# A change to a kernel

A Trainium2 kernel in raw Bass. Each change is traced through the code before it is run; then its result is given, and at the end why.

## The inputs

From the reference program:

~~~python
kernel_name = 'mk_audio_tower_d1_tok_audfeat1024_r4_ddba73'
~~~

The reference program's inputs, by name, type and shape:

~~~text
x: float32 [16, 256, 128]
L0_tok_W: float32 [256, 640]
L0_tok_b: float32 [256]
L0_tok_gamma: float32 [256]
L0_tok_beta: float32 [256]
L0_tok_running_mean: float32 [256]
L0_tok_running_var: float32 [256]
L0_attn_Wq: float32 [256, 256]
L0_attn_Wk: float32 [256, 256]
L0_attn_Wv: float32 [256, 256]
L0_attn_Wo: float32 [256, 256]
L0_attn_bo: float32 [256]
L0_attn_rel_emb: float32 [32, 16]
L0_ffn_w_gate: float32 [768, 256]
L0_ffn_w_up: float32 [768, 256]
L0_ffn_w_down: float32 [256, 768]
~~~

## The kernel

This version passes the check below. Parts that the changes do not touch are left out, as marked.

~~~python
import itertools
import math
from contextlib import ExitStack
import numpy as np
import concourse.bass as bass
from concourse import mybir
F32, F16, BF16 = mybir.dt.float32, mybir.dt.float16, mybir.dt.bfloat16
I16, U16, I32 = mybir.dt.int16, mybir.dt.uint16, mybir.dt.int32
ALU = mybir.AluOpType
ACT = mybir.ActivationFunctionType
X = mybir.AxisListType.X
ABSMAX = bass.bass_isa.ReduceOp.absmax
B, T, D = 16, 256, 128
CTX = 5
N = T - CTX + 1
TT = N // 2
C = 256
H, DH = 16, 16
KT = C // 128
NP = 256
G = 4
INNER, MT = 768, 6
BUCKETS, MAXDIST = 32, 128
LINE = TT - 1 + N
MASKED = -3.0e38
EPS = 1e-5
QMAX, WQMAX, BLOCK = 32767.0, 7.0, 32
FLOOR = 1e-12
CH, UW = 8, 3 * 2 * N
P1_ROWS, P2_ROWS = 65, 66
TWO_ONES = float(np.ones(2, np.float16).view(np.float32)[0])
W_CONV, W_Q, W_K, W_V, W_O, W_GATE, W_UP, W_DOWN = range(8)
def bucket_onehot():
    n = np.arange(-(TT - 1), N)
    large = BUCKETS // 2 + (np.log(np.maximum(n, 1) / (BUCKETS // 2)) / math.log(MAXDIST / (BUCKETS // 2))
                            * (BUCKETS - BUCKETS // 2)).astype(np.int64)
    bucket = np.where(n < BUCKETS // 2, n, np.minimum(large, BUCKETS - 1))
    hot = ((np.arange(BUCKETS)[:, None] == bucket[None, :]) & (n >= 0)[None, :]).astype(np.float32)
    return np.concatenate([hot, hot[:, ::-1]], axis=1)
def audio_tower(nc, x, cw, cb, gamma, beta, rmean, rvar, wq, wk, wv, wo, bo, rel, wg, wu, wd, hot, out):
    with ExitStack() as ctx:
        def sb(name, shape, dt=F32, scope=None):
            return (scope or ctx).enter_context(nc.sbuf_tensor(name, shape, dt))
        def sem(name):
            return ctx.enter_context(nc.semaphore(name))
        ps = ctx.enter_context(nc.psum_tensor("ps", [128, 8, 512], F32))
        line_t = nc.dram_tensor("line_t", (H, LINE), F32)
        line_n = nc.dram_tensor("line_n", (H, LINE), BF16)
        res = nc.dram_tensor("res", (B, TT, 2 * C), F32)
        up_raw = nc.dram_tensor("up_raw", (CH, 2, 128, UW), F32)
        identf = sb("identf", [128, 128])
        x2t = sb("x2t", [128, B, KT, N])
        wscale = sb("wscale", [128, 8])
        winv = sb("winv", [128, 8])
        wgT = sb("wgT", [128, 2, KT, INNER], F16)
        wuT = sb("wuT", [128, 2, KT, INNER], F16)
        wdT = sb("wdT", [128, 2, MT, C], F16)
        amax_x = sb("amax_x", [128, B])
        names = """nhalf_set w_loaded ff_in var_in rstd_out ffT_ps ff_hi ff_lo consts wamax wall wpow winv_s wdq_s wdq_i wdq_w wT_ps wT_hi wT_lo wabs lines_ps lines_sb
            lines_dram bias_in anti_r antib_r flipT_ps flipN_ps biasT_r biasN_r vec_ready cbx_r vec_in ident pool_init dve_init act_init
            x_in xT_ps xh_r xl_r conv_ps relu_r v1_r h_r hb_r bns_r mv_r ve_r rstd_r nb_r xn_r
            xnT_ps xnh_r xnl_r q_ps k_ps v_ps qh_r ql_r kh_r kl_r va_r stack_in
            p1_ps mx_r mT_ps mneg_r mneg_in p2_ps sb_r exp_r pv_ps osb_r oT_ps rc_r on_r onT_ps onh_r onl_r
            wo_ps h2_r spilled bns2_r mv2_r ve2_r rstd2_r nb2_r nm2_r nm_r xn2_r x2T_ps x2_r ax_r
            xi_r xqh_r xq_r ag_r ared par sc_r ap_r ao_r oq_r oh_r ol_r""".split()
        names += [n + str(i) for n in "g_ps g_r u_ps raw_r raw_out raw_in gq_r sig_r sq_r p_r au_r uq_r g2_r o_r".split()
                  for i in range(2)]
        names += [n + str(i) for n in "dn_ps h_in y_r y_out".split() for i in range(4)]
        S = {n: sem(n) for n in names}
        def wait(eng, name, count):
            if isinstance(count, int) and count <= 0:
                return
            eng.wait_ge(S[name], count)
        def from_zero(eng, end, body):
            body(0)
            with eng.Fori(1, end) as i:
                body(i)
        def unregistered(eng, b):
            if not isinstance(b, int):
                eng.wait_ge(S["ident"], 2)
        def valued(eng, count):
            return count if isinstance(count, int) else eng.compute_val(count)
        pa = ctx.enter_context(ExitStack())
        def sba(name, shape, dt=F32):
            return sb(name, shape, dt, pa)
        identb = sba("identb", [128, 128], BF16)
# ... lines 87 to 90 left out
        biasN = sba("biasN", [128, H, N], BF16)
# ... lines 92 to 97 left out
        va = [sba(f"va{i}", [128, 2, H, 32]) for i in range(2)]
        qh, ql, kh, kl = (sba(n, [128, 2, NP], F16) for n in ("qh", "ql", "kh", "kl"))
        mneg = sba("mneg", [H, NP], F16)
# ... lines 101 to 104 left out
        FF, NB = MT * C, MT * C // BLOCK
# ... lines 106 to 111 left out
        flipN = sb("flipN", [128, H, N], BF16, pw)
        anti = sb("anti", [128, TT], F32, pw)
        antib = sb("antib", [128, TT], BF16, pw)
# ... lines 115 to 127 left out
        rstd_line = nc.dram_tensor("rstd_line", (C,), F32)
        def bcast(v):
            return bass.AP(v.tensor, v.offset, [[0, 128], [1, C]])
        def ff_view(i):
            return ff_n[:, i, :].rearrange("p (m c) -> p m c", m=MT if i < 2 else 2)
# ... lines 133 to 144 left out
        banks = [blocks[i:i + 4] for i in range(0, len(blocks), 4)]
        ff_banks = [ff_blocks[i:i + 4] for i in range(0, len(ff_blocks), 4)]
        def bank_dst(group, part):
            n = len(group)
            _, w, k, m, _ = group[0]
            cols = w.shape[3]
            flat = w[:, part, :, :].rearrange("p k c -> p (k c)")
            at = k * cols + m * 128
            return flat[:, at:at + n * 128], n
        def heads(km, i):
            if i < 2:
                return sq_n[:, i, km // 2, :].rearrange("p (s m r) -> p m r s", s=8, m=2)[:, km % 2]
            return sq_n[:, i, km // 2, km % 2 * 128:km % 2 * 128 + 128]
        def square(w, part, km, i):
            cols = w[:, part, km // 2, km % 2 * 128:km % 2 * 128 + 128]
            return cols.rearrange("p (r s) -> p r s", s=8) if i < 2 else cols
        def power(dve, cols, nth):
            dve.wait_ge(S["wall"], nth)
            nc.vector.tensor_scalar(wal[:, cols], wal[:, cols], 1e-30, None, ALU.max).then_inc(S["wpow"], 1)
            dve.wait_ge(S["wpow"], 3 * nth - 2)
            nc.vector.tensor_scalar(wal[:, cols].bitcast(I32), wal[:, cols].bitcast(I32), 0x7F800000, None,
                                    ALU.bitwise_and).then_inc(S["wpow"], 1)
            dve.wait_ge(S["wpow"], 3 * nth - 1)
            nc.vector.tensor_scalar(wscale[:, cols], wal[:, cols], 1.0 / 64, None, ALU.mult).then_inc(S["wpow"], 1)
            dve.wait_ge(S["wpow"], 3 * nth)
            nc.vector.reciprocal(winv[:, cols], wscale[:, cols]).then_inc(S["winv_s"], 1)
        def bias_terms(pool):
            done = itertools.count(1)
            def step(ins):
                ins.then_inc(S["cbx_r"], 1)
                pool.wait_ge(S["cbx_r"], next(done))
# ... lines 176 to 184 left out
        CBX = 2 + 1 + 3 * 3 - 1
        with nc.Block() as block:
            @block.sync
            def _(sp):
                sp.dma_start(hot_s[:], hot).then_inc(S["consts"], 16)
                sp.dma_start(rel_s[:], rel).then_inc(S["consts"], 16)
                sp.dma_start(cw_n[:], cw.rearrange("(o p) k -> p o k", p=128)).then_inc(S["w_loaded"], 16)
                for i, w in enumerate(sq_dram):
                    sp.dma_start(sq_n[:, i], w.rearrange("(k p) c -> p k c", p=128)).then_inc(S["w_loaded"], 16)
                sp.wait_ge(S["lines_sb"], 4)
                sp.dma_start(line_t.ap(), lt_s[:]).then_inc(S["lines_dram"], 16)
                sp.dma_start(line_n.ap(), ln_s[:]).then_inc(S["lines_dram"], 16)
                sp.wait_ge(S["lines_dram"], 32)
                sp.dma_start(flipT[0:TT], bass.AP(line_t, 0, [[1, TT], [LINE, H], [1, N]])).then_inc(S["bias_in"], 16)
                sp.dma_start(flipN[0:TT], bass.AP(line_n, 0, [[1, TT], [LINE, H], [1, N]])).then_inc(S["bias_in"], 16)
# ... lines 200 to 226 left out
            def _(dve):
# ... lines 228 to 249 left out
                for t in (qh, ql, kh, kl):
                    nc.vector.memset(t[:, :, N:NP], 0.0).then_inc(S["dve_init"], 1)
                nc.vector.memset(mneg[:, N:NP], 0.0).then_inc(S["dve_init"], 1)
                dve.wait_ge(S["ident"], 2)
                nc.vector.tensor_copy(identb[:], identf[:]).then_inc(S["dve_init"], 1)
                dve.wait_ge(S["anti_r"], 2)
                nc.vector.tensor_copy(antib[:], anti[:]).then_inc(S["antib_r"], 1)
                power(dve, slice(0, 5), 1)
                dve.wait_ge(S["winv_s"], 1)
# ... lines 259 to 261 left out
                for j, group in enumerate(banks):
# ... lines 263 to 266 left out
                    nc.vector.scalar_tensor_tensor(lo, ps[:, 2 + j, 0:128 * n], winv[:, col:col + 1], hi,
                                                   ALU.mult, ALU.subtract).then_inc(S["wT_lo"], 1)
                for i, w in enumerate((wqT, wkT, wvT, woT)):
                    dve.wait_ge(S["wT_hi"], len(banks) + 4 * i + 4)
                    for km in range(2 * KT):
                        nc.vector.scalar_tensor_tensor(square(w, 1, km, i), heads(km, i), winv[:, 1 + i:2 + i],
                                                       square(w, 0, km, i), ALU.mult, ALU.subtract
                                                       ).then_inc(S["wT_lo"], 1)
                for i in range(H // 2):
                    dve.wait_ge(S["flipN_ps"], i + 1)
                    nc.vector.tensor_copy(biasN[0:TT, 2 * i:2 * i + 2].rearrange("p h n -> p (h n)"),
                                          ps[0:TT, i % 2, 0:2 * N]).then_inc(S["biasN_r"], 1)
            @block.scalar
            def _(act):
                act.dma_start(var[:], rvar.rearrange("(p k) -> p k", p=128)).then_inc(S["var_in"], 16)
                for i, v in enumerate(vec_dram):
                    dst = bc[:, i, :] if i < 4 else vec[:, i - 4, :]
                    act.dma_start(dst, bcast(v)).then_inc(S["vec_in"], 16)
                act.wait_ge(S["vec_ready"], 2)
                act.dma_start(rstd_line.ap().rearrange("(p k) -> p k", p=128), var[:]).then_inc(S["rstd_out"], 16)
# ... lines 287 to 299 left out
                for i in range(H // 2):
                    act.wait_ge(S["flipT_ps"], i + 1)
                    nc.scalar.activation(biasT[0:TT, 2 * i:2 * i + 2].rearrange("p h n -> p (h n)"),
                                         ps[0:TT, 6 + i % 2, 0:2 * N], ACT.Copy).then_inc(S["biasT_r"], 1)
            @block.tensor
            def _(pe):
                pe.wait_ge(S["consts"], 32)
                for i in range(2):
                    nc.tensor.matmul(ps[0:H, i, 0:LINE], rel_s[:], hot_s[:, i * LINE:(i + 1) * LINE],
                                     start=True, stop=True).then_inc(S["lines_ps"], 1)
                pe.wait_ge(S["ident"], 2)
                pe.wait_ge(S["w_loaded"], 80)
                for j, group in enumerate(banks):
                    for n, g in enumerate(group):
                        last = nc.tensor.transpose(ps[:, 2 + j, n * 128:(n + 1) * 128], g[0], identf[:])
                    last.then_inc(S["wT_ps"], 1)
                pe.wait_ge(S["bias_in"], 32)
                pe.wait_ge(S["antib_r"], 1)
                pe.wait_ge(S["lines_sb"], 4)
                for i in range(H // 2):
                    pair = slice(2 * i, 2 * i + 2)
                    if i >= 2:
                        pe.wait_ge(S["biasT_r"], i - 1)
                        pe.wait_ge(S["biasN_r"], i - 1)
                    nc.tensor.matmul(ps[0:TT, 6 + i % 2, 0:2 * N], anti[0:TT], flipT[0:TT, pair], start=True, stop=True
                                     ).then_inc(S["flipT_ps"], 1)
                    nc.tensor.matmul(ps[0:TT, i % 2, 0:2 * N], antib[0:TT], flipN[0:TT, pair], start=True, stop=True
                                     ).then_inc(S["flipN_ps"], 1)
        pw.close()
        xin = sba("xin", [128, 2, D])
        xh, xl = sba("xh", [128, T], F16), sba("xl", [128, T], F16)
        h = sba("h", [128, 2, C])
        hall = sba("hall", [128, B, 2 * C])
        bns, bns2 = sba("bns", [128, 2, 6]), sba("bns2", [128, 2, 6])
        mv, mv2 = sba("mv", [128, 2, 2]), sba("mv2", [128, 2, 2])
        ve, ve2 = sba("ve", [128, 2]), sba("ve2", [128, 2])
        rstd, rstd2 = sba("rstd", [128, 2]), sba("rstd2", [128, 2])
        nb, nb2 = sba("nb", [128, 2]), sba("nb2", [128, 2])
        xn, xn2 = sba("xn", [128, 2, C]), sba("xn2", [128, 2, C])
        xnh, xnl = sba("xnh", [128, KT, N], F16), sba("xnl", [128, KT, N], F16)
        mx = sba("mx", [128, 2, H])
        sbr = sba("sbr", [128, 4, 2 * N])
        pt = sba("pt", [128, 2, 3, 2 * N])
        osb = sba("osb", [128, G, N])
        rc = sba("rc", [128, 2, H])
        on = sba("on", [128, 2, C])
        onh, onl = sba("onh", [128, KT, N], F16), sba("onl", [128, KT, N], F16)
        OB, MB = 4, 6
        def pieces(kind, off, first, end):
            return [(kind, off, n) for n in range(first, end)]
        P2, P1 = pieces("P2", 0, 0, 12), pieces("P1", 1, 0, 12)
        PE_ORDER = [P2[0], ("k", 1, 0), ("k", 1, 1), P2[1], ("conv", 2, 0), ("PV", -1, 3), P2[2], P2[3],
                    ("conv", 2, 1), P2[4], ("conv", 2, 2), P2[5], ("OT0", -1, 0), ("conv", 2, 3), ("conv", 2, 4),
                    ("PV", 0, 0), P1[0], ("OT1", -1, 0), P1[1], ("conv", 2, 5), P1[2], P1[3],
                    ("onT", -1, 0), P1[4], ("v", 1, 0), P1[5], P1[6], ("wo", -1, 0), P1[7],
                    ("wo", -1, 1), P1[8], ("v", 1, 1), P1[9], P1[10], ("xT", 3, 0), P1[11], ("PV", 0, 1), ("xnT", 2, 0),
                    P2[6], P2[7], P2[8], ("mT", 1, 0), ("q", 2, 0), P2[9], ("x2T", -1, 0), P2[10], ("q", 2, 1),
                    P2[11], ("PV", 0, 2)]
        DVE_ORDER = [P2[0], P2[1], ("kl", 1), P2[2], P2[3], P2[4], P2[5], ("on", -1, 0), P1[0], ("on", -1, 1),
                     P1[1], P1[2], P1[3], P1[4], ("onl", -1), P1[5], P1[6],
                     ("stats", 2), P1[7], ("h2", -1), P1[8], P1[9], ("stats2", -1), P1[10], ("xl", 3), P1[11],
                     ("xnl", 2), P2[6], P2[7], P2[8], P2[9], P2[10], ("ql", 2), P2[11]]
        ACT_ORDER = [P2[0], ("kh", 1), P2[1], ("osb", -1, 3), P2[2], P2[3], P2[4], P2[5], ("osb", 0, 0),
                     ("relu", 2), ("onh", -1), ("xn", 2), ("va", 1), ("xh", 3), ("xnh", 2), ("osb", 0, 1), ("xn2", -1),
                     P2[6], ("mneg", 1), P2[7], P2[8], ("x2", -1), P2[9], ("qh", 2), P2[10], ("osb", 0, 2), P2[11]]
        FF_BANKS = len(ff_banks)
        FF_DVE = {(-2, ("stats", 2)): [("ffabs", 0), ("ffdq", 0, 0)],
                  (-2, ("xnl", 2)): [("ffdq", 0, 1)], (-1, ("kl", 1)): [("ffdq", 0, 2), ("ffpow", 0)]}
        FF_ACT = {(-1, ("relu", 2)): [("ffhi", 0, j) for j in range(6)],
                  (-1, ("xn", 2)): [("ffhi", 0, j) for j in range(6, FF_BANKS - 1)],
                  (-1, ("va", 1)): [("ffhi", 0, FF_BANKS - 1)]}
        for c in range(12):
            FF_DVE[B - 1, P2[c]] = [("ax", c - B + 1)]
        for c, at in zip(range(12, B), (("on", -1, 1), ("onl", -1), ("h2", -1), ("stats2", -1))):
            FF_DVE[B, at] = [("ax", c - B)]
        FF_PE = {(-1, P1[2]): [("ffT", 0, 0), ("ffT", 0, 1)]}
        for j in range(FF_BANKS):
            FF_DVE[-1, P1[j + 2]] = [("fflo", 0, j)]
            if j >= 2:
                FF_PE[-1, P1[j + 2]] = [("ffT", 0, j)]
        def step_order(order, ff, b):
            if not isinstance(b, int):
                return order
            todo = []
            for st in order:
                if runs(b, st[1]):
                    todo += [st] + ff.get((b, st), [])
            return todo
        MISC = [[("conv", "relu_r", 1, 1, 2), ("v", "va_r", 1, 1, 1), ("xnT", "xnl_r", 1, 1, 2),
# ... lines 389 to 394 left out
        PIECES = [st for st in PE_ORDER if st[0] in ("P1", "P2")]
        score_bank = {(kind, n): i % 4 for i, (kind, off, n) in enumerate(PIECES)}
        def runs(b, off):
            return not isinstance(b, int) or 0 <= b + off < B
        def misc_free(pe, stage, b):
            r, i = misc_at[stage]
            i -= 1
            for back in range(5):
                while i >= 0:
                    _, name, per, n, off = MISC[r][i]
                    if runs(b - back if isinstance(b, int) else b, off):
                        return wait(pe, name, per * (b - back + off) + n)
                    i -= 1
                i += len(MISC[r])
        def score_free(pe, st, b):
            i = PIECES.index(st) - 4
            for back in range(5):
                while i >= 0:
                    kind, off, n = PIECES[i]
                    if runs(b - back if isinstance(b, int) else b, off):
                        return wait(pe, "sb_r" if kind == "P2" else "mx_r", 12 * (b - back + off) + n + 1)
                    i -= 4
                i += len(PIECES)
        def piece_heads(n):
            g, j = n // 3, n % 3
            if j == 2:
                return range(4 * g, 4 * g + 4), TT
            return range(4 * g + 2 * j, 4 * g + 2 * j + 2), N
        def three(out_ap, pairs):
            todo = []
            for (ah, al), (bh, bl) in pairs:
                todo += [(ah, bh), (al, bh), (ah, bl)]
            for i, (a, w) in enumerate(todo):
                last = nc.tensor.matmul(out_ap, a, w, start=(i == 0), stop=(i == len(todo) - 1))
            return last
        def pe_step(pe, b, par):
            odd = 1 - par
            for st in step_order(PE_ORDER, FF_PE, b):
# ... lines 433 to 436 left out
                if name == "ffT":
                    wait(pe, "wdq_w", part // (FF_BANKS // 3) + 1)
                    wait(pe, "ff_lo", part - 1)
                    for n, g in enumerate(ff_banks[part]):
                        last = nc.tensor.transpose(ps[:, OB + part % 2, n * 128:(n + 1) * 128], g[0], identf[:])
                    last.then_inc(S["ffT_ps"], 1)
                elif name == "xT":
                    wait(pe, "x_in", 16 * (c + 1))
                    misc_free(pe, name, b)
                    nc.tensor.transpose(bank[:, 0:128], xin[:, 0], identf[:])
                    nc.tensor.transpose(bank[:, 128:256], xin[:, 1], identf[:]).then_inc(S["xT_ps"], 1)
                elif name == "conv":
                    if part == 0:
# ... lines 450 to 484 left out
                    todo += [(w[:, 1, k, cols], xnh[:, k]) for k in range(KT)]
                    for i, (a, v) in enumerate(todo):
                        last = nc.tensor.matmul(bank[:, part * N:(part + 1) * N], a, v, start=(i == 0),
                                                stop=(i == 5))
                    if part == 1:
                        last.then_inc(S[name + "_ps"], 1)
                elif name == "v":
                    if part == 0:
                        misc_free(pe, name, b)
                    rows = slice(part * TT, (part + 1) * TT)
                    last = three(bank[0:TT, part * C:(part + 1) * C],
                                 [((xnh[:, k, rows], xnl[:, k, rows]), (wvT[:, 0, k], wvT[:, 1, k]))
                                  for k in range(KT)])
                    if part == 1:
                        last.then_inc(S["v_ps"], 1)
                elif name == "P1":
                    if part == 0:
                        wait(pe, "stack_in", 96 * (c + 1))
                    score_free(pe, st, b)
                    heads, w = piece_heads(part)
                    qt = slice(0, TT) if w == TT else slice(TT, N)
                    dst = ps[0:TT, score_bank[name, part], 0:2 * N]
                    nc.tensor.matmul(dst, identb[0:TT, 0:TT], biasN[0:TT, heads[0]:heads[-1] + 1, N - w:N],
                                     start=True, stop=True)
                    for n, hd in enumerate(heads):
                        last = nc.tensor.matmul(dst[:, n * w:(n + 1) * w], qS[odd][0:P1_ROWS, hd, qt],
                                                kS[odd][0:P1_ROWS, hd, 0:w], start=False, stop=True,
                                                skip_group_check=True)
                    last.then_inc(S["p1_ps"], 1)
                elif name == "mT":
                    wait(pe, "mx_r", 12 * (c + 1))
                    misc_free(pe, name, b)
                    for t in range(2):
                        last = nc.tensor.matmul(bank[0:H, t * TT:(t + 1) * TT], mx[0:TT, t, :], identf[0:TT, 0:TT],
                                                start=True, stop=True)
                    last.then_inc(S["mT_ps"], 1)
                elif name == "P2":
                    if part == 0:
                        wait(pe, "mneg_in", 16 * (c + 1))
                    score_free(pe, st, b)
                    heads, w = piece_heads(part)
                    kt = slice(TT, N) if w == TT else slice(0, TT)
                    for n, hd in enumerate(heads):
                        last = nc.tensor.matmul(ps[0:TT, score_bank[name, part], n * w:(n + 1) * w],
                                                kS[par][0:P2_ROWS, hd, kt], qS[par][0:P2_ROWS, hd, N - w:N],
                                                start=True, stop=True)
                    last.then_inc(S["p2_ps"], 1)
                elif name == "PV":
                    g, vc = part, va[odd if off else par]
                    if isinstance(c, int) and c == 0:
                        wait(pe, "ff_lo", FF_BANKS)
                    wait(pe, "exp_r", 12 * c + 3 * (g + 1))
                    wait(pe, "va_r", c + 1)
                    wait(pe, "osb_r", 4 * c + g - 1)
                    p = pt[0:TT, g % 2]
                    for i in range(4):
                        nc.tensor.matmul(ps[32 * i:32 * i + 32, OB + g % 2, 0:N], vc[0:TT, 0, 4 * g + i, :],
                                         p[:, i // 2, (i % 2) * N:(i % 2) * N + N], start=True, stop=True,
                                         skip_group_check=True)
                    for i in range(4):
                        last = nc.tensor.matmul(ps[32 * i:32 * i + 32, OB + g % 2, TT:N],
                                                vc[0:TT, 1, 4 * g + i, :], p[:, 2, i * TT:(i + 1) * TT],
                                                start=False, stop=True, skip_group_check=True)
                    last.then_inc(S["pv_ps"], 1)
                elif name in ("OT0", "OT1"):
                    t = int(name[2])
                    wait(pe, "osb_r", 4 * (c + 1))
                    misc_free(pe, name, b)
                    for g in range(G):
                        last = nc.tensor.transpose(bank[0:TT, g * 128:(g + 1) * 128],
                                                   osb[:, g, t * TT:(t + 1) * TT], identf[:])
                    last.then_inc(S["oT_ps"], 1)
                elif name == "onT":
                    wait(pe, "on_r", 2 * (c + 1))
                    misc_free(pe, name, b)
                    for k in range(KT):
                        for t in range(2):
                            last = nc.tensor.transpose(bank[:, k * N + t * TT:k * N + (t + 1) * TT],
                                                       on[0:TT, t, k * 128:(k + 1) * 128], identf[0:TT, 0:TT])
                    last.then_inc(S["onT_ps"], 1)
                elif name == "wo":
                    if part == 0:
                        wait(pe, "onh_r", c + 1)
                        wait(pe, "onl_r", c + 1)
                        misc_free(pe, name, b)
                    rows = slice(part * TT, (part + 1) * TT)
# ... lines 571 to 583 left out
        def misc(stage):
            return ps[:, misc_bank[stage], :]
        def whole(ap):
            return ap[:].rearrange("p k n -> p (k n)")
        def hall_of(c):
            return hall[0:TT, c, :] if isinstance(c, int) else hall[0:TT, bass.ds(c, 1), :].rearrange("p a n -> p (a n)")
        def x2t_of(c):
            return x2t[:, c] if isinstance(c, int) else x2t[:, bass.ds(c, 1)].rearrange("p a k n -> p (a k) n")
        def dve_step(dve, b, par):
            for st in step_order(DVE_ORDER, FF_DVE, b):
                name, off = st[0], st[1]
                c = b + off
                if name == "ffabs":
                    dve.wait_ge(S["ff_in"], 48)
                    for i in range(3):
                        nc.vector.tensor_reduce(ff_s[:, i], ff_n[:, i].rearrange("p (a b) -> p a b", b=BLOCK), X,
                                                ALU.max, apply_absolute_value=True).then_inc(S["wabs"], 1)
                    for i in range(3):
                        dve.wait_ge(S["wabs"], i + 1)
# ... lines 603 to 627 left out
                elif name == "P2":
# ... lines 629 to 632 left out
                    nc.vector.tensor_tensor(sbr[0:TT, n % 4].rearrange("p (h w) -> p h w", w=w),
                                            ps[0:TT, score_bank[name, n], 0:2 * N].rearrange("p (h w) -> p h w", w=w),
                                            biasT[0:TT, heads[0]:heads[-1] + 1, 0:w], ALU.add).then_inc(S["sb_r"], 1)
                elif name == "P1":
                    n = st[2]
                    heads, w = piece_heads(n)
                    wait(dve, "p1_ps", 12 * c + n + 1)
                    if n == 0:
                        wait(dve, "mT_ps", c)
                    nc.vector.tensor_reduce(mx[0:TT, 0 if w == TT else 1, heads[0]:heads[-1] + 1],
                                            ps[0:TT, score_bank[name, n], 0:2 * N].rearrange("p (h w) -> p h w", w=w),
                                            X, ALU.max).then_inc(S["mx_r"], 1)
                elif name == "xl":
                    wait(dve, "xh_r", c + 1)
                    wait(dve, "conv_ps", c)
                    nc.vector.tensor_tensor(xl[:], misc("xT")[:, 0:T], xh[:], ALU.subtract).then_inc(S["xl_r"], 1)
                elif name in ("stats", "stats2"):
                    if name == "stats":
# ... lines 651 to 675 left out
                elif name == "on":
                    t = st[2]
                    src = misc(f"OT{t}")[0:TT].rearrange("p (h e) -> p h e", e=32)
                    wait(dve, "oT_ps", 2 * c + t + 1)
                    wait(dve, "onT_ps", c)
                    nc.vector.reciprocal(rc[0:TT, t], src[:, :, DH]).then_inc(S["rc_r"], 1)
                    wait(dve, "rc_r", 2 * c + t + 1)
                    nc.vector.tensor_tensor(on[0:TT, t].rearrange("p (h e) -> p h e", e=DH), src[:, :, 0:DH],
                                            rc[0:TT, t].unsqueeze(2).broadcast_to([TT, H, DH]), ALU.mult
                                            ).then_inc(S["on_r"], 1)
                elif name == "onl":
                    wait(dve, "onh_r", c + 1)
                    wait(dve, "wo_ps", c)
                    nc.vector.tensor_tensor(whole(onl), misc("onT")[:, 0:2 * N], whole(onh), ALU.subtract
                                            ).then_inc(S["onl_r"], 1)
                elif name == "h2":
                    wait(dve, "wo_ps", c + 1)
# ... lines 693 to 699 left out
                                            ).then_inc(S["ax_r"], 1)
        def act_step(act, b, par):
            odd = 1 - par
            for st in step_order(ACT_ORDER, FF_ACT, b):
                name, off = st[0], st[1]
                c = b + off
                if name == "ffhi":
                    group = ff_banks[st[2]]
                    act.wait_ge(S["winv_s"], 2)
                    act.wait_ge(S["ffT_ps"], st[2] + 1)
                    nc.scalar.activation(bank_dst(group, 0)[0], ps[:, OB + st[2] % 2, :], ACT.Copy,
                                         scale=winv[:, group[0][4]:group[0][4] + 1]).then_inc(S["ff_hi"], 1)
                elif name == "P2":
                    n = st[2]
                    wait(act, "sb_r", 12 * c + n + 1)
                    wait(act, "pv_ps", 4 * c + n // 3 - 1)
                    nc.scalar.activation(pt[0:TT, n // 3 % 2, n % 3], sbr[0:TT, n % 4], ACT.Exp
                                         ).then_inc(S["exp_r"], 1)
                elif name == "osb":
                    g = st[2]
                    wait(act, "pv_ps", 4 * c + g + 1)
                    if g == 0:
                        wait(act, "oT_ps", 2 * c)
                    nc.scalar.activation(osb[:, g], ps[:, OB + g % 2, 0:N], ACT.Copy).then_inc(S["osb_r"], 1)
                elif name == "xh":
                    wait(act, "xT_ps", c + 1)
                    wait(act, "conv_ps", c)
                    nc.scalar.activation(xh[:], misc("xT")[:, 0:T], ACT.Copy).then_inc(S["xh_r"], 1)
                elif name == "relu":
                    wait(act, "conv_ps", c + 1)
                    wait(act, "xn_r", 2 * c)
                    wait(act, "hb_r", c)
                    nc.scalar.activation(h[0:TT], misc("conv")[0:TT].rearrange("p (t c) -> p t c", t=2), ACT.Relu,
                                         scale=wscale[0:TT, 0:1]).then_inc(S["relu_r"], 1)
                elif name in ("xn", "xn2"):
                    if name == "xn":
                        src, dst, r, o, sfx, read = h, xn, rstd, nb, "", "xnT_ps"
# ... lines 737 to 741 left out
                    for t in range(2):
                        nc.scalar.activation(dst[0:TT, t], src[0:TT, t], ACT.Identity, bias=o[0:TT, t:t + 1],
                                             scale=r[0:TT, t:t + 1]).then_inc(S[f"xn{sfx}_r"], 1)
                elif name == "mneg":
                    wait(act, "mT_ps", c + 1)
                    wait(act, "mneg_in", 16 * c)
                    nc.scalar.activation(mneg[:, 0:N], misc("mT")[0:H, 0:N], ACT.Copy, scale=-1.0
                                         ).then_inc(S["mneg_r"], 1)
                elif name == "xnh":
                    wait(act, "xnT_ps", c + 1)
                    wait(act, "v_ps", c)
                    nc.scalar.activation(whole(xnh), misc("xnT")[:, 0:2 * N], ACT.Copy).then_inc(S["xnh_r"], 1)
                elif name in ("qh", "kh"):
                    hi, col = (qh, 0) if name == "qh" else (kh, 1)
                    wait(act, name[0] + "_ps", c + 1)
                    wait(act, "stack_in", 96 * c)
                    nc.scalar.activation(hi[:, :, 0:N], misc(name[0])[:, 0:2 * N].rearrange("p (m n) -> p m n", m=2),
                                         ACT.Copy, scale=qks[:, col:col + 1]).then_inc(S[name + "_r"], 1)
                elif name == "va":
                    wait(act, "v_ps", c + 1)
                    wait(act, "pv_ps", 4 * (c - 1))
                    nc.scalar.activation(va[odd][0:TT, :, :, 0:DH],
                                         misc("v")[0:TT].rearrange("p (t h e) -> p t h e", t=2, h=H), ACT.Copy,
                                         scale=wscale[0:TT, W_V:W_V + 1]).then_inc(S["va_r"], 1)
                elif name == "onh":
                    wait(act, "onT_ps", c + 1)
                    wait(act, "wo_ps", c)
                    nc.scalar.activation(whole(onh), misc("onT")[:, 0:2 * N], ACT.Copy).then_inc(S["onh_r"], 1)
                elif name == "x2":
                    wait(act, "x2T_ps", c + 1)
                    nc.scalar.activation(x2t_of(c), misc("x2T")[:, 0:2 * N].rearrange("p (k n) -> p k n", k=KT),
                                         ACT.Copy).then_inc(S["x2_r"], 1)
        def pool_norm(pool, c, m, v, r, o, sfx):
            wait(pool, f"mv{sfx}_r", 2 * (c + 1))
            wait(pool, f"xn{sfx}_r", 2 * c)
            nc.gpsimd.tensor_tensor(v[0:TT], m[0:TT, :, 1], epsc[0:TT], ALU.add).then_inc(S[f"ve{sfx}_r"], 1)
            nc.gpsimd.tensor_tensor(o[0:TT], m[0:TT, :, 0], minus[0:TT], ALU.mult).then_inc(S[f"nm{sfx}_r"], 1)
            wait(pool, f"ve{sfx}_r", c + 1)
            nc.gpsimd.tensor_tensor(r[0:TT], v[0:TT], nhalf[0:TT], ALU.pow).then_inc(S[f"rstd{sfx}_r"], 1)
            wait(pool, f"rstd{sfx}_r", c + 1)
            wait(pool, f"nm{sfx}_r", c + 1)
            nc.gpsimd.tensor_tensor(o[0:TT], o[0:TT], r[0:TT], ALU.mult).then_inc(S[f"nb{sfx}_r"], 1)
# ... lines 784 to 803 left out
        def load_x(sp, c):
            unregistered(sp, c)
            wait(sp, "xT_ps", c)
            src = x[c] if isinstance(c, int) else x[bass.ds(c, 1)].rearrange("a t d -> (a t) d")
            sp.dma_start(xin[:], src.rearrange("(a p) d -> p a d", p=128)).then_inc(S["x_in"], 16)
# ... lines 809 to 836 left out
        INIT = 2 + 2 + 2 + 4 + 1 + 1 + 2
        with nc.Block() as block:
            @block.tensor
            def _(pe):
                pe.wait_ge(S["dve_init"], INIT)
                for b in range(-3, 2):
                    pe_step(pe, b, b % 2)
                with pe.Fori(1, 6) as k:
                    for par in range(2):
                        pe_step(pe, 2 * k + par, par)
                for b in range(12, 17):
                    pe_step(pe, b, b % 2)
            @block.vector
            def _(dve):
                dve.wait_ge(S["dve_init"], INIT)
                for b in range(-3, 2):
                    dve_step(dve, b, b % 2)
                with dve.Fori(1, 6) as k:
                    for par in range(2):
                        dve_step(dve, 2 * k + par, par)
                for b in range(12, 17):
                    dve_step(dve, b, b % 2)
            @block.scalar
            def _(act):
                act.wait_ge(S["dve_init"], INIT)
                for b in range(-3, 2):
                    act_step(act, b, b % 2)
                with act.Fori(1, 6) as k:
                    for par in range(2):
                        act_step(act, 2 * k + par, par)
                for b in range(12, 17):
                    act_step(act, b, b % 2)
            @block.gpsimd
            def _(pool):
                for b in range(-3, 2):
                    pool_step(pool, b, b % 2)
                with pool.Fori(1, 6) as k:
                    for par in range(2):
                        pool_step(pool, 2 * k + par, par)
                for b in range(12, 17):
                    pool_step(pool, b, b % 2)
# ... lines 878 to 900 left out
        def small(dve, ins):
            done[0] += 1
            ins.then_inc(S["sc_r"], 1)
            dve.wait_ge(S["sc_r"], done[0])
        def least(dve, unit, to):
            small(dve, nc.vector.reciprocal(col["t"], col[unit]))
            small(dve, nc.vector.tensor_scalar(col[to], col["t"], FLOOR, None, ALU.mult))
        def step_of(dve, name, least_step, s, inv):
            small(dve, nc.vector.tensor_scalar(col[s], col[name], 1.0 / QMAX, least_step, ALU.mult, ALU.max))
            small(dve, nc.vector.reciprocal(col[inv], col[s]))
        def times(dve, to, a, b):
            small(dve, nc.vector.tensor_tensor(col[to], col[a], b, ALU.mult))
        def over_partitions(pool, n, src, dst):
            pool.wait_ge(S["ared"], n)
            nc.gpsimd.partition_all_reduce(col[dst], col[src], 128, ABSMAX).then_inc(S["par"], 1)
        def unit(u):
            return gat[:, bass.ds(u, 1), :].rearrange("p a n -> p (a n)")
        def amax_at(i, u):
            return amax[:, i, bass.ds(u, 1)]
        XC = 2 * KT * N
        xf = x2t[:].rearrange("p b k n -> p (b k n)")
        xq = xf.bitcast(F16)
        def product(w, c, hf):
            for j in range(3):
                m = slice((3 * hf + j) * 128, (3 * hf + j + 1) * 128)
                i = 0
                for wp, xp in ((0, 0), (0, 1), (1, 0)):
                    for k in range(KT):
                        rhs = xq[:, bass.ds(c * 2 * XC + xp * XC + k * 2 * N, 2 * N)]
                        last = nc.tensor.matmul(ps[:, 3 * hf + j, 0:2 * N], w[:, wp, k, m], rhs,
                                                start=(i == 0), stop=(i == 5))
                        i += 1
            return last
        def banks_of(hf):
            return ps[:, 3 * hf:3 * hf + 3, 0:2 * N]
        def three_rows(ap):
            return ap.rearrange("p (j n) -> p j n", j=3)
# ... lines 938 to 944 left out
        def turn(i):
            return CH - 1 if isinstance(i, int) else i - 1
# ... lines 947 to 953 left out
                def integers(c):
                    wait(dve, "xq_r", c)
                    nc.vector.tensor_scalar(xi[:].rearrange("p (k b n) -> p k b n", k=KT, b=2),
                                            x2t[:, bass.ds(2 * c, 2)].rearrange("p b k n -> p k b n"),
                                            col["inv_x"], None, ALU.mult).then_inc(S["xi_r"], 1)
                    wait(dve, "xqh_r", c + 1)
                    nc.vector.tensor_tensor(xq[:, bass.ds(c * 2 * XC + XC, XC)], xi[:],
                                            xq[:, bass.ds(c * 2 * XC, XC)], ALU.subtract).then_inc(S["xq_r"], 1)
                def largest(c):
                    for hf in range(2):
                        wait(dve, f"g_r{hf}", c + 1)
                        nc.vector.tensor_reduce(amax_at(0, 2 * c + hf), unit(2 * c + hf), X, ALU.max,
                                                apply_absolute_value=True).then_inc(S["ag_r"], 1)
# ... lines 967 to 971 left out
                def body(c):
                    integers(c + 1)
                    largest(c)
# ... lines 975 to 984 left out
                def body(c):
                    for hf in range(2):
                        wait(dve, f"raw_r{hf}", c + 1)
                        nc.vector.tensor_reduce(amax_at(1, 2 * c + hf), raw[hf][:], X, ALU.max,
                                                apply_absolute_value=True).then_inc(S[f"au_r{hf}"], 1)
                        wait(dve, f"sq_r{hf}", c + 1)
                        wait(dve, f"gq_r{hf}", c + 1)
                        nc.vector.scalar_tensor_tensor(unit(2 * c + hf), sq[hf][:], 65535.0, gq[hf][:], ALU.min,
                                                       ALU.mult).then_inc(S[f"p_r{hf}"], 1)
                        wait(dve, f"p_r{hf}", c + 1)
                        nc.vector.tensor_reduce(amax_at(2, 2 * c + hf), unit(2 * c + hf), X, ALU.max,
                                                apply_absolute_value=True).then_inc(S["ap_r"], 1)
# ... lines 997 to 1010 left out
                def body(i):
                    for hf in range(2):
                        wait(dve, f"uq_r{hf}", i + 1)
                        wait(dve, f"g2_r{hf}", i + 1)
                        nc.vector.tensor_tensor(unit(2 * turn(i) + hf), g2[hf][:], gq[hf][:], ALU.mult
                                                ).then_inc(S[f"o_r{hf}"], 1)
                    for hf in range(2):
                        wait(dve, f"o_r{hf}", i + 1)
                        nc.vector.tensor_reduce(amax_at(3, 2 * turn(i) + hf), unit(2 * turn(i) + hf), X, ALU.max,
                                                apply_absolute_value=True).then_inc(S["ao_r"], 1)
# ... lines 1021 to 1027 left out
                def body(c):
                    for hf in range(2):
                        wait(pe, "xq_r", c + 1)
                        wait(pe, f"g_r{hf}", c)
                        product(wgT, c, hf).then_inc(S[f"g_ps{hf}"], 1)
# ... lines 1033 to 1036 left out
                def body(c):
                    for hf in range(2):
                        wait(pe, f"raw_r{hf}", c)
                        product(wuT, c, hf).then_inc(S[f"u_ps{hf}"], 1)
# ... lines 1041 to 1044 left out
                def high(c):
                    wait(act, "xi_r", c + 1)
                    nc.scalar.activation(xq[:, bass.ds(c * 2 * XC, XC)], xi[:], ACT.Copy).then_inc(S["xqh_r"], 1)
                def keep(c):
                    for hf in range(2):
                        wait(act, f"g_ps{hf}", c + 1)
                        nc.scalar.activation(three_rows(unit(2 * c + hf)), banks_of(hf), ACT.Copy
                                             ).then_inc(S[f"g_r{hf}"], 1)
                high(0)
                def body(c):
                    high(c + 1)
                    keep(c)
# ... lines 1057 to 1075 left out
                def body(i):
                    for hf in range(2):
                        if isinstance(i, int) and hf == 0:
                            wait(act, "sc_r", scalars_at[3])
                        wait(act, f"o_r{hf}", i)
                        nc.scalar.activation(g2[hf][:], unit(2 * turn(i) + hf), ACT.Copy, scale=col["inv_p"]
                                             ).then_inc(S[f"g2_r{hf}"], 1)
# ... lines 1083 to 1087 left out
                def body(c):
                    for hf in range(2):
                        count = valued(pool, c + 1)
                        unregistered(pool, c)
                        wait(pool, f"sig_r{hf}", count)
                        wait(pool, f"p_r{hf}", c)
                        nc.gpsimd.tensor_scalar(sq[hf][:], sig[hf][:], 65536.0, 0.0, ALU.mult, ALU.add
                                                ).then_inc(S[f"sq_r{hf}"], 1)
# ... lines 1096 to 1098 left out
                def body(i):
                    for hf in range(2):
                        if not isinstance(i, int):
                            count = valued(pool, 16 * i)
                            unregistered(pool, i)
                            wait(pool, f"raw_in{hf}", count)
                        if isinstance(i, int) and hf == 0:
                            wait(pool, "sc_r", scalars_at[3])
                        wait(pool, f"o_r{hf}", i)
                        nc.gpsimd.tensor_scalar(gq[hf][:], raw[hf][:], col["inv_u"], 0.0, ALU.mult, ALU.add
                                                ).then_inc(S[f"uq_r{hf}"], 1)
# ... lines 1110 to 1113 left out
                def body(c):
                    for hf in range(2):
                        wait(sp, f"raw_r{hf}", c + 1)
                        sp.dma_start(up_raw.ap()[bass.ds(c, 1), hf].rearrange("a p n -> (a p) n"), raw[hf][:]
                                     ).then_inc(S[f"raw_out{hf}"], 16)
# ... lines 1119 to 1132 left out
        def flat(t, hf):
            return t[:, 3 * hf:3 * hf + 3].rearrange("p m n -> p (m n)")
# ... lines 1135 to 1137 left out
                def body(k):
                    for par in range(2):
                        c = 2 * k + par
                        wait(act, "ol_r", 2 * c)
                        for hf in range(2):
                            nc.scalar.activation(flat(oq, hf), unit(2 * c + hf), ACT.Copy, scale=col["inv_o"]
                                                 ).then_inc(S["oq_r"], 1)
                            wait(act, "oq_r", 2 * c + hf + 1)
                            if hf == 0:
                                for bb in range(2):
                                    wait(act, f"dn_ps{2 * par + bb}", k)
                            nc.scalar.activation(flat(oh[par], hf), flat(oq, hf), ACT.Copy).then_inc(S["oh_r"], 1)
# ... lines 1150 to 1152 left out
                def low(k, par):
                    c = 2 * k + par
                    for hf in range(2):
                        wait(dve, "oh_r", 2 * c + hf + 1)
                        if hf == 0:
                            for bb in range(2):
                                wait(dve, f"dn_ps{2 * par + bb}", k)
                        nc.vector.tensor_tensor(flat(ol[par], hf), flat(oq, hf), flat(oh[par], hf), ALU.subtract
                                                ).then_inc(S["ol_r"], 1)
                def finish(k, par):
                    for bb in range(2):
                        s = 2 * par + bb
                        wait(dve, f"dn_ps{s}", k + 1)
                        wait(dve, f"h_in{s}", 16 * (k + 1))
                        wait(dve, f"y_out{s}", 16 * k)
                        nc.vector.scalar_tensor_tensor(y[s][0:TT], ps[0:TT, s, :], col["size_y"][0:TT],
                                                       hin[s][0:TT], ALU.mult, ALU.add).then_inc(S[f"y_r{s}"], 1)
# ... lines 1170 to 1172 left out
                def body(k):
                    low(k, 1)
                    finish(k, 0)
                    low(k + 1, 0)
                    finish(k, 1)
# ... lines 1178 to 1202 left out
                def load(k, s):
                    sp.dma_start(hin[s][0:TT], res.ap()[bass.ds(4 * k + s, 1)].rearrange("a p n -> (a p) n")
                                 ).then_inc(S[f"h_in{s}"], 16)
                def store(k, s):
                    count = valued(sp, k + 1)
                    dst = out[bass.ds(4 * k + s, 1)].rearrange("a (t p) c -> p (a t) c", p=TT)
                    unregistered(sp, k)
                    wait(sp, f"y_r{s}", count)
                    sp.dma_start(dst, y[s][0:TT].rearrange("p (t c) -> p t c", t=2)).then_inc(S[f"y_out{s}"], 16)
                for s in range(4):
                    load(0, s)
                def body(k):
                    for s in range(4):
                        store(k, s)
                        load(k + 1, s)
# ... lines 1218 to 1222 left out
def kernel(x, L0_tok_W, L0_tok_b, L0_tok_gamma, L0_tok_beta, L0_tok_running_mean, L0_tok_running_var, L0_attn_Wq,
# ... lines 1224 to 1232 left out
    for name, a in given.items():
        arrays["in_" + name] = np.ascontiguousarray(a)
        args[name] = nc.dram_tensor("in_" + name, arrays["in_" + name].shape, F32, kind="ExternalInput").ap()
    out = nc.dram_tensor("out", (B, N, C), F32, kind="ExternalOutput").ap()
# ... lines 1237 to 1240 left out
~~~

## The check

Each version is built for the chip and then run in the instruction-level simulator with its race detector on. The run must end, and the outputs must be finite and agree with the reference within bounds. A version can fail by a data race, a semaphore race, a deadlock, NaN or inf, wrong values, a read of memory that it has not written, or a refusal by the build. The simulator fills memory that was never written with NaN and refuses most reads of bytes that still belong to an earlier tile.

## Change 1, to the kernel above

~~~diff
--- before.py
+++ after.py
@@ -60,7 +60,7 @@
             lines_dram bias_in anti_r antib_r flipT_ps flipN_ps biasT_r biasN_r vec_ready cbx_r vec_in ident pool_init dve_init act_init
             x_in xT_ps xh_r xl_r conv_ps relu_r v1_r h_r hb_r bns_r mv_r ve_r rstd_r nb_r xn_r
             xnT_ps xnh_r xnl_r q_ps k_ps v_ps qh_r ql_r kh_r kl_r va_r stack_in
-            p1_ps mx_r mT_ps mneg_r mneg_in p2_ps sb_r exp_r pv_ps osb_r oT_ps rc_r on_r onT_ps onh_r onl_r
+            marked seed_r p1_ps mx_r mT_ps mneg_r mneg_in p2_ps sb_r exp_r pv_ps osb_r oT_ps rc_r on_r onT_ps onh_r onl_r
             wo_ps h2_r spilled bns2_r mv2_r ve2_r rstd2_r nb2_r nm2_r nm_r xn2_r x2T_ps x2_r ax_r
             xi_r xqh_r xq_r ag_r ared par sc_r ap_r ao_r oq_r oh_r ol_r""".split()
         names += [n + str(i) for n in "g_ps g_r u_ps raw_r raw_out raw_in gq_r sig_r sq_r p_r au_r uq_r g2_r o_r".split()
@@ -325,6 +325,11 @@
                                      ).then_inc(S["flipT_ps"], 1)
                     nc.tensor.matmul(ps[0:TT, i % 2, 0:2 * N], antib[0:TT], flipN[0:TT, pair], start=True, stop=True
                                      ).then_inc(S["flipN_ps"], 1)
+                for i in range(4):
+                    pe.wait_ge(S["biasN_r"], H // 2)
+                    pe.wait_ge(S["wT_lo"], len(banks))
+                    nc.tensor.matmul(ps[0:TT, i, 0:2 * N], antib[0:TT], flipN[0:TT, 0:2], start=True, stop=True
+                                     ).then_inc(S["marked"], 1)
         pw.close()
         xin = sba("xin", [128, 2, D])
         xh, xl = sba("xh", [128, T], F16), sba("xl", [128, T], F16)
@@ -359,9 +364,12 @@
                      P1[1], P1[2], P1[3], P1[4], ("onl", -1), P1[5], P1[6],
                      ("stats", 2), P1[7], ("h2", -1), P1[8], P1[9], ("stats2", -1), P1[10], ("xl", 3), P1[11],
                      ("xnl", 2), P2[6], P2[7], P2[8], P2[9], P2[10], ("ql", 2), P2[11]]
-        ACT_ORDER = [P2[0], ("kh", 1), P2[1], ("osb", -1, 3), P2[2], P2[3], P2[4], P2[5], ("osb", 0, 0),
-                     ("relu", 2), ("onh", -1), ("xn", 2), ("va", 1), ("xh", 3), ("xnh", 2), ("osb", 0, 1), ("xn2", -1),
-                     P2[6], ("mneg", 1), P2[7], P2[8], ("x2", -1), P2[9], ("qh", 2), P2[10], ("osb", 0, 2), P2[11]]
+        SEED = pieces("seed", 1, 0, 12)
+        ACT_ORDER = [P2[0], ("kh", 1), P2[1], ("osb", -1, 3), P2[2], SEED[0], P2[3], SEED[1], P2[4], SEED[2], P2[5],
+                     SEED[3], ("osb", 0, 0), SEED[4], SEED[5], ("relu", 2), SEED[6], ("onh", -1), SEED[7], SEED[8],
+                     ("xn", 2), SEED[9], ("va", 1), SEED[10], ("xh", 3), SEED[11], ("xnh", 2), ("osb", 0, 1),
+                     ("xn2", -1), P2[6], ("mneg", 1), P2[7], P2[8], ("x2", -1), P2[9], ("qh", 2), P2[10],
+                     ("osb", 0, 2), P2[11]]
         FF_BANKS = len(ff_banks)
         FF_DVE = {(-2, ("stats", 2)): [("ffabs", 0), ("ffdq", 0, 0)],
                   (-2, ("xnl", 2)): [("ffdq", 0, 1)], (-1, ("kl", 1)): [("ffdq", 0, 2), ("ffpow", 0)]}
@@ -500,12 +508,10 @@
                 elif name == "P1":
                     if part == 0:
                         wait(pe, "stack_in", 96 * (c + 1))
-                    score_free(pe, st, b)
+                    wait(pe, "seed_r", 12 * c + part + 1)
                     heads, w = piece_heads(part)
                     qt = slice(0, TT) if w == TT else slice(TT, N)
                     dst = ps[0:TT, score_bank[name, part], 0:2 * N]
-                    nc.tensor.matmul(dst, identb[0:TT, 0:TT], biasN[0:TT, heads[0]:heads[-1] + 1, N - w:N],
-                                     start=True, stop=True)
                     for n, hd in enumerate(heads):
                         last = nc.tensor.matmul(dst[:, n * w:(n + 1) * w], qS[odd][0:P1_ROWS, hd, qt],
                                                 kS[odd][0:P1_ROWS, hd, 0:w], start=False, stop=True,
@@ -527,7 +533,7 @@
                     for n, hd in enumerate(heads):
                         last = nc.tensor.matmul(ps[0:TT, score_bank[name, part], n * w:(n + 1) * w],
                                                 kS[par][0:P2_ROWS, hd, kt], qS[par][0:P2_ROWS, hd, N - w:N],
-                                                start=True, stop=True)
+                                                start=(n == 0), stop=True, skip_group_check=True)
                     last.then_inc(S["p2_ps"], 1)
                 elif name == "PV":
                     g, vc = part, va[odd if off else par]
@@ -715,6 +721,16 @@
                     wait(act, "pv_ps", 4 * c + n // 3 - 1)
                     nc.scalar.activation(pt[0:TT, n // 3 % 2, n % 3], sbr[0:TT, n % 4], ACT.Exp
                                          ).then_inc(S["exp_r"], 1)
+                elif name == "seed":
+                    n = st[2]
+                    if isinstance(c, int) and c == 0 and n == 0:
+                        wait(act, "biasN_r", H // 2)
+                        wait(act, "marked", 4)
+                    score_free(act, ("P1", off, n), b)
+                    heads, w = piece_heads(n)
+                    nc.scalar.activation(ps[0:TT, score_bank["P1", n], 0:2 * N].rearrange("p (h w) -> p h w", w=w),
+                                         biasN[0:TT, heads[0]:heads[-1] + 1, N - w:N], ACT.Copy
+                                         ).then_inc(S["seed_r"], 1)
                 elif name == "osb":
                     g = st[2]
                     wait(act, "pv_ps", 4 * c + g + 1)
~~~

### Trace

1. Hunks in order.
 - Names: two semaphores, `marked` and `seed_r`, are added.
 - First block, tensor queue: four matmuls of `antib`, `flipN[0:TT, 0:2]` into PSUM banks 0..3, columns 0:504 (N = 252, TT = 126), each adding 1 to `marked`.
 - `ACT_ORDER`: twelve `seed` stages with offset 1 are interleaved, from after `P2[2]` to after `("xh", 3)`.
 - P1 on TensorE: `score_free` and the identity-times-`biasN` matmul go; `wait(pe, "seed_r", 12 * c + part + 1)` comes.
 - P2 on TensorE: `start=True` becomes `start=(n == 0)`, with `skip_group_check=True`.
 - `act_step`: a `seed` branch copies `biasN` to the score bank in PSUM and increments `seed_r`.

2. Semaphore budget. The printed name lists give about 110 plain names plus 28 and 16 numbered ones, so two more stay below the 256 on the core, of which some are reserved. Likely closed.

3. Marking matmuls: do they disturb live banks? Banks 0 and 1 were last read by the `biasN` copies, and `pe.wait_ge(S["biasN_r"], H // 2)` waits for all 8. Banks 2 and up held `wT` blocks. The low-half operation reads both the bank and `hi`, so it comes after the high half, and `pe.wait_ge(S["wT_lo"], len(banks))` follows it. The waits close that question.

4. Do the marking matmuls still read `flipN` or `antib` when that space is reused after `pw.close()`? `hall`, 32768 bytes per partition, is the large later tile. Its contents follow `h`, which follows `relu` and `conv_ps`, a later TensorE instruction; the Trainium skill (TensorE page) says matmuls complete in program order. `xin` is loaded earlier by DMA, and the layout around `pw` is partly left out, so its address cannot be formed. That remains a small open possibility, depending also on what ends a block.

5. Does P1 add onto the seed? The Trainium skill, on PSUM, says that ScalarE writes leave the written bits alone and that a matmul without the first flag adds where the bit is set. For c = 0 the marking matmuls set the bits on columns 0:504 of banks 0..3, in all four quadrants, since 126 partitions round up to 128. P2 clears the bank's bits at n = 0. Its later heads find clear bits, overwrite and set them: 2 × 252 or 4 × 126 both cover 504 columns. All bits are therefore set again before the next seed. Values hold.

6. Seed operand legality: the input is bf16 SBUF, the output is fp32 PSUM, and both views are [126, heads, w] with heads × w = 504. ScalarE may write 4-byte elements to PSUM. `biasN` is written by VectorE, and the first seed waits for `biasN_r` 8. Legal.

7. Bank reuse by seeds. `PIECES` runs P2 0..5, P1 0..11, P2 6..11, so P1[n] is index 6 + n in bank (6 + n) % 4. Seed 0 waits for P2[2] through `sb_r`, seed 3 for P2[5], and seed n from 4 up for `mx_r` of P1[n-4]. At b = -1 the P2 stages do not run, so seeds 0..3 find no predecessor and seed 4 waits for `mx_r` 1. P1 dropped `score_free`, but its wait on `seed_r` carries that order. No collision.

8. Steady state, a middle trip such as b = 4: does any ACT stage ahead of a seed need a TensorE stage that is behind the matching P1?
 - Seeds 4 and 5 need P1[0] and P1[1], which need seeds 0 and 1.
 - `relu` needs conv part 5, after P1[1].
 - `onh` needs `onT`, after P1[3].
 - `xn` needs `stats`, which on VectorE follows P1[6]; seed 6 comes before `xn`.
 - `va` needs v part 1, after P1[8]; seeds 7 and 8 come before `va`.
 - `xh` needs `xT`, after P1[10]; seed 10 comes before `xh`.
 - `xnh` needs `xnT`, after P1[11]; seed 11 comes before `xnh`.
 On these printed orders the loop trips close without a cycle. The last trip with offset 1 is b = 14; at b = 15 both seed and P1 drop out through `runs`.

9. The prologue trip b = -1 adds feed-forward work through `step_order`: `todo += [st] + ff.get((b, st), [])`. Here c = 0 for seeds and P1. `FF_ACT` has `(-1, ("relu", 2)): [("ffhi", 0, j) for j in range(6)]`, and relu runs because b + 2 = 1. ACT therefore issues: seeds 0..3, seeds 4 and 5, `relu`, `ffhi` 0, 1, 2, 3, 4, 5, and only then seed 6.

10. TensorE at b = -1. `FF_PE` places ffT 0 and 1 after P1[2], and for j from 2 up `FF_PE[-1, P1[j + 2]] = [("ffT", 0, j)]`. That gives P1[2], ffT 0, ffT 1, P1[3], onward to P1[4], ffT 2, v part 0, P1[5], ffT 3, P1[6], ffT 4, then P1[7], ffT 5. The branch does `last.then_inc(S["ffT_ps"], 1)`, one per bank.

11. Can ACT reach seed 6? `act.wait_ge(S["ffT_ps"], st[2] + 1)` makes `ffhi` 4 wait for `ffT_ps` 5, which is ffT 4. On TensorE ffT 4 stands after P1[6]. P1[6] does `wait(pe, "seed_r", 12 * c + part + 1)` = 7. Only seeds 0..5 have been issued, so `seed_r` is at most 6. Seed 6 is behind `ffhi` 4 on the ACT queue.

12. Could another increment break the loop? The printed lines increment `seed_r` only in the seed branch and `ffT_ps` only in the ffT branch. The waits are at fixed values in straight-line code, as b = -1 is a Python integer. Even before that point, `ffhi` 0..3 can complete: ffT 3 stands after P1[5], whose wait of 6 is met by seed 5, itself needing only P1[1]'s reduction. ACT thus stops exactly at `ffhi` 4 with `ffT_ps` = 4, and TensorE at P1[6] with `seed_r` = 6. The old P1[6] waited only for `mx_r` of P1[2], which VectorE supplies, so the cycle is new.

13. Do the left-out lines alter this? The missing head of `pe_step` and parts of `act_step` cannot move stages, because the order comes from the printed lists. `FF_BANKS` is at least 6, as `range(6)` is used for `ffhi`; with 12 blocks of each feed-forward weight it is 9. So ffT 4 exists.

14. Weighing: the written bits, bank reuse and operand rules hold, and the overlay of the freed space is only a remote possibility. The cycle between `ffhi` 4 (needs ffT 4) and P1[6] (needs seed 6) is met on every schedule in trip b = -1, before any output exists. The forecast is that the run stops there with ACT and TensorE waiting on each other.

Verdict before the run: it deadlocks (chance of passing: 3 in 100).

### Result

The version deadlocked.

~~~text
DeadlockException: Deadlock detected!
simulate(): machine quiescent with 12 timeline(s) still parked — deadlock:
  Core 0: ACT waits for PE, PE waits for ACT.
  The program has branches, so an instruction said to be still to come may never run.
  Core 0: ACT is stuck at I-3795 (Activation, kernel.py:716): ffT_ps (Sem105) is 4 and must be >= 5. PE I-503 (Matmult, kernel.py:449) would add 1, but comes 6 instructions after I-496, where PE is stuck; 4 more instructions would add to it.
  Core 0: PE is stuck at I-496 (Matmult, kernel.py:516): seed_r (Sem165) is 6 and must be >= 7. ACT I-3800 (Activation, kernel.py:731) would add 1, but comes 3 instructions after I-3795, where ACT is stuck; 89 more instructions would add to it.
  Core 0: SP is stuck at I-5019 (DMACopy, kernel.py:852): mneg_r (Sem169) is 0 and must be >= 1. ACT I-3833 (Activation, kernel.py:764) would add 1, but comes 23 instructions after I-3795, where ACT is stuck; 7 more instructions would add to it.
  Core 0: PL is stuck at I-4783 (EventSemaphore, just before kernel.py:793): mv_r (Sem147) i
~~~

## Trying a fix

Step 11 found this: ACT holds with `ffT_ps` 4 of 5, PE with `seed_r` 6 of 7. With `FF_PE` left as it is, the repair must put `SEED[j + 2]` before `ffhi` j. `ffhi` 5, 7 and 8 break the same rule, so `FF_ACT` is mended as a whole.

~~~diff
--- before.py
+++ after.py
@@ -374,7 +374,7 @@
         FF_DVE = {(-2, ("stats", 2)): [("ffabs", 0), ("ffdq", 0, 0)],
                   (-2, ("xnl", 2)): [("ffdq", 0, 1)], (-1, ("kl", 1)): [("ffdq", 0, 2), ("ffpow", 0)]}
-        FF_ACT = {(-1, ("relu", 2)): [("ffhi", 0, j) for j in range(6)],
-                  (-1, ("xn", 2)): [("ffhi", 0, j) for j in range(6, FF_BANKS - 1)],
-                  (-1, ("va", 1)): [("ffhi", 0, FF_BANKS - 1)]}
+        FF_ACT = {(-1, ("relu", 2)): [("ffhi", 0, j) for j in range(4)]}
+        for j in range(4, FF_BANKS):
+            FF_ACT[-1, SEED[j + 2]] = [("ffhi", 0, j)]
         for c in range(12):
             FF_DVE[B - 1, P2[c]] = [("ax", c - B + 1)]
~~~

Every `ffhi` j now follows the seed that lets TensorE reach ffT j. In the other direction seed n needs `mx_r` of P1[n-4], which on VectorE follows `fflo` up to n-7; those `ffhi` stages are ahead. Counts stay the same. What remains is what the stop may have hidden: the marking matmuls still reading `flipN` in reused space, and how the simulator treats adding onto a ScalarE seed. Chance of passing: 77 in 100.

The patched version passed the check.

The run confirms the new `ffhi` places and that no hidden fault fails this check; it was not run on a chip. The patch cures the cycle, weakens no wait and keeps every seed: `ffhi` 4, 5, 7 and 8 lose only their places ahead of the seeds that TensorE needs first, and `ffhi` 6 moves ahead of `xn`. The try's argument about `fflo` rests in part on left-out lines, which hold the waits of that stage. "must put `SEED[j + 2]` before `ffhi` j" is too strict for j = 1: ffT 1 follows P1[2], so seed 2 is enough. No run tested the reuse of `flipN`'s space alone.

## Why change 1 failed

An engine held at a wait never reaches its later increments, so a stage that waits on another engine must stand behind everything of its own that the other engine needs first. This comes from code and message. The Trainium skill's PSUM page calls ScalarE's queue strict FIFO and the TensorE page keeps matmuls in program order, so a chip would hang too (not run). Before the change, `score_free` made P1[6] wait only for VectorE's `mx_r`.

The trace in hindsight. The forecast was right, and steps 9 to 11 decided it by merging the feed-forward stages into both queues. Step 13's nine banks rested on left-out block lists; the message supports it: ffT 4 plus "4 more instructions" reaches ffT 8. Step 8's last seed trip, b = 14, fits as well: after seed 6 there remain 5 + 24 + 24 + 36 = 89 seeds, the printed number. Step 4's doubt about freed space rested on left-out layout. The patched version keeps the marking matmuls, so that doubt and the seeded accumulation of steps 5 to 7 are settled for the simulator only.

To carry over. When a change makes one engine's in-order stage wait for another engine's new stage, merge in the work inserted only in special trips, here b = -1, and check that each new producer stands ahead of every wait on that engine which depends on its consumer.
